# A change to a kernel

A Trainium2 kernel in Tile. Each change is traced through the code before it is run; then its result is given, and at the end why.

## The inputs

From the reference program:

~~~python
kernel_name = 'mk_prb_d1_jaxref_r4_ac90a2'
_drawn_inputs = setup_inputs
def setup_inputs(seed: int=0):
    np.random.seed(seed)
    _w = jnp.asarray
    def _L0_attn_setup():
        import jax, jax.numpy as jnp
        import numpy as np
        EMBED_DIM = 256
        NUM_HEADS = 16
        HEAD_DIM = EMBED_DIM // NUM_HEADS
        B, T = (2, 512)
        key = jax.random.key(seed)
        ks = jax.random.split(key, 7)
        s = 0.02
        return {'x': jax.random.normal(ks[0], (B, T, EMBED_DIM), dtype=jnp.float32), 'Wq': jax.random.normal(ks[1], (EMBED_DIM, EMBED_DIM), dtype=jnp.float32) * s, 'bq': jax.random.normal(ks[2], (EMBED_DIM,), dtype=jnp.float32) * s, 'Wkv': jax.random.normal(ks[3], (2 * HEAD_DIM, EMBED_DIM), dtype=jnp.float32) * s, 'bkv': jax.random.normal(ks[4], (2 * HEAD_DIM,), dtype=jnp.float32) * s, 'Wo': jax.random.normal(ks[5], (EMBED_DIM, EMBED_DIM), dtype=jnp.float32) * s, 'bo': jax.random.normal(ks[6], (EMBED_DIM,), dtype=jnp.float32) * s}
    _L0_attn_in = _L0_attn_setup()
    def _L0_ffn_setup():
        import jax, jax.numpy as jnp
        import numpy as np
        from jax import lax
        TOP_K = 1
        key = jax.random.key(seed)
        ks = jax.random.split(key, 9)
        B, N, C = (4, 512, 256)
        E, L, R = (6, 100, 16)
        return {'feats': jax.random.normal(ks[0], (B, N, C), jnp.float32), 'A': jax.random.normal(ks[1], (E, L, R), jnp.float32) * 0.05, 'B': jax.random.normal(ks[2], (E, R, C), jnp.float32) * 0.05, 'w_gate': jax.random.normal(ks[3], (C, E), jnp.float32) * 0.02, 'wt_w': jax.random.normal(ks[4], (C, C), jnp.float32) * (1.0 / np.sqrt(C)), 'wt_b': jax.random.normal(ks[5], (C,), jnp.float32) * 0.01, 'wd_w': jax.random.normal(ks[6], (C, C), jnp.float32) * (1.0 / np.sqrt(C)), 'wd_b': jax.random.normal(ks[7], (C,), jnp.float32) * 0.01, 'scale': jnp.full((1,), 0.001, jnp.float32)}
    _L0_ffn_in = _L0_ffn_setup()
    _d = {'L0_attn_x': _L0_attn_in['x'], 'L0_attn_Wq': _L0_attn_in['Wq'], 'L0_attn_bq': _L0_attn_in['bq'], 'L0_attn_Wkv': _L0_attn_in['Wkv'], 'L0_attn_bkv': _L0_attn_in['bkv'], 'L0_attn_Wo': _L0_attn_in['Wo'], 'L0_attn_bo': _L0_attn_in['bo'], 'L0_ffn_A': _L0_ffn_in['A'], 'L0_ffn_B': _L0_ffn_in['B'], 'L0_ffn_w_gate': _L0_ffn_in['w_gate'], 'L0_ffn_wt_w': _L0_ffn_in['wt_w'], 'L0_ffn_wt_b': _L0_ffn_in['wt_b'], 'L0_ffn_wd_w': _L0_ffn_in['wd_w'], 'L0_ffn_wd_b': _L0_ffn_in['wd_b'], 'L0_ffn_scale': _L0_ffn_in['scale']}
    _x0 = _d['L0_attn_x']
    _d['L0_attn_x'] = jax.random.normal(jax.random.fold_in(jax.random.key(seed), 1), (16, 512, 256), dtype=_x0.dtype)
    del _x0
    return _d
def setup_inputs(seed=0):
    import zlib
    import numpy as np
    out = dict(_drawn_inputs(seed))
    spreads = {}
    factors = {'L0_attn_Wq': 8.0,
     'L0_attn_bq': 8.0,
     'L0_attn_Wkv': 8.0,
     'L0_attn_bkv': 8.0,
     'L0_attn_Wo': 8.0,
     'L0_attn_bo': 5.436,
     'L0_ffn_A': 8.0,
     'L0_ffn_B': 8.0,
     'L0_ffn_w_gate': 8.0,
     'L0_ffn_wt_w': 8.0,
     'L0_ffn_wt_b': 8.0,
     'L0_ffn_wd_w': 8.0,
     'L0_ffn_wd_b': 8.0}
    for name, (base, spread) in spreads.items():
        noise = np.random.default_rng([zlib.crc32(name.encode()), seed]).standard_normal(out[name].shape)
        drawn = base * np.exp(spread * noise) if base else spread * noise
        out[name] = jnp.asarray(drawn.astype(out[name].dtype))
    for name, factor in factors.items():
        out[name] = (out[name] * factor).astype(out[name].dtype)
    return out
~~~

## The kernel

This version passes the check below.

~~~python
from contextlib import ExitStack
import concourse.bass as bass
import concourse.tile as tile
from concourse import bass_isa, mybir
from concourse.masks import make_identity
from concourse._compat import with_exitstack
F32 = mybir.dt.float32
FR = mybir.dt.float32r
BF = mybir.dt.bfloat16
AF = mybir.ActivationFunctionType
ALU = mybir.AluOpType
AX = mybir.AxisListType
PSUM = bass.MemoryType.PSUM
DRAM = bass.MemoryType.DRAM
NEG = -3.0e38
EXP_ZERO = -87.33654475
LOG_EPS = -15.942385152878742
@with_exitstack
def tile_kernel(ctx, tc, x, Wq, bq, Wkv, bkv, Wo, bo, A, B, w_gate, wt_w, wt_b, wd_w, wd_b, scale, out):
    nc = tc.nc
    ctx.enter_context(tc.manual_schedule())
    NB, T, C = x.shape
    E, L, R = A.shape
    H, D = 16, 16
    ER = E * R
    KR = 7 * D
    KS = KR + 3
    NU = ER + 2
    NM = C + 2
    NE = C + E + 2 * D
    HT = T // 2
    SL = 32
    nc.scalar.preload_act_table_set("natural_log_exp_and_others")
    const = ctx.enter_context(tc.tile_pool(name="const", bufs=1))
    dram = ctx.enter_context(tc.tile_pool(name="dram", bufs=3, space=DRAM))
    sb1 = ctx.enter_context(tc.tile_pool(name="sb1", bufs=1))
    sb2 = ctx.enter_context(tc.tile_pool(name="sb2", bufs=2))
    sb3 = ctx.enter_context(tc.tile_pool(name="sb3", bufs=3))
    ps_s = ctx.enter_context(tc.tile_pool(name="ps_s", bufs=2, space=PSUM))
    ps_o = ctx.enter_context(tc.tile_pool(name="ps_o", bufs=1, space=PSUM))
    ps_m = ctx.enter_context(tc.tile_pool(name="ps_m", bufs=3, space=PSUM))
    def bank(name):
        return ps_m.tile([128, 512], F32, tag="m", name=name)
    def mm3(ps, a, b, first=True, last=True):
        (a1, a2), (b1, b2) = a, b
        nc.tensor.matmul(ps, a1, b1, start=first, stop=False)
        nc.tensor.matmul(ps, a1, b2, start=False, stop=False)
        nc.tensor.matmul(ps, a2, b1, start=False, stop=last)
    def split(eng, p1, p2, src):
        eng.tensor_scalar(p1, src, 1.0, 0.0, ALU.mult, ALU.add)
        eng.tensor_tensor(p2, src, p1.bitcast(F32), ALU.subtract)
    def split3(parts, src, tmp):
        g = nc.gpsimd
        g.tensor_scalar(parts[:, 0], src, 1.0, 0.0, ALU.mult, ALU.add)
        g.tensor_tensor(tmp, src, parts[:, 0], ALU.subtract)
        g.tensor_scalar(parts[:, 1], tmp, 1.0, 0.0, ALU.mult, ALU.add)
        g.tensor_tensor(parts[:, 2], tmp, parts[:, 1], ALU.subtract)
    def at(pair, *idx):
        return (pair[0][idx], pair[1][idx])
    ALL = slice(None)
    def cols(t, n=128):
        return slice(t * n, t * n + n)
    scr = [sb3.tile([128, 2, 2, C], F32, tag="P", bufs=4, name=f"scr{i}") for i in range(4)]
    def load(shape, src, name, t=None):
        if t is None:
            t = const.tile(shape, F32, name=name)
        nc.sync.dma_start(t, src)
        return t
    xts = {}
    def load_x(b):
        xts[b] = sb2.tile([128, 4, C], F32, tag="xt", name=f"xt{b}")
        nc.sync.dma_start(xts[b], x[b].rearrange("(q p) c -> p q c", p=128))
    load_x(0)
    wq_s = load(None, Wq.rearrange("(j p) c -> p j c", p=128), None, scr[0][:, 0])
    bq_s = load([128, 2], bq.rearrange("(j p) -> p j", p=128), "bq_s")
    wd_s = load(None, wd_w.rearrange("(j p) c -> p j c", p=128), None, scr[0][:, 1])
    sc_s = load([128, 1], scale.unsqueeze(0).to_broadcast([128, 1]), "sc_s")
    wkv_s = load([2 * D, C], Wkv, "wkv_s")
    e1f = scr[3].rearrange("p a b c -> p (a b c)")[:, 0 : 2 * NE].rearrange("p (k e) -> p k e", k=2)
    nc.sync.dma_start(e1f[:, :, C : C + E], w_gate.rearrange("(k p) e -> p k e", p=128))
    kvb_s = load([128, 1, 2 * D], bkv.unsqueeze(0).unsqueeze(0).to_broadcast([128, 1, 2 * D]), "kvb_s")
    b_s = load([ER, C], B.rearrange("e r c -> (e r) c"), "b_s")
    a_s = load([L, E, R], A.rearrange("e l r -> l e r"), "a_s")
    wt_s = load(None, wt_w.rearrange("(j p) c -> p j c", p=128), None, scr[1][:, 0])
    yT = const.tile([128, 2, NU], F32, name="yT")
    mrow = const.tile([1, NM], F32, name="mrow")
    nc.sync.dma_start(mrow[:, 0:C], wd_b.unsqueeze(0))
    wo_s = load(None, Wo.rearrange("(j p) c -> p j c", p=128), None, scr[1][:, 1])
    bo_s = load([1, C], bo.unsqueeze(0), "bo_s")
    ident = const.tile([128, 128], F32, name="ident")
    make_identity(nc, ident)
    ident_b = const.tile([128, 128], BF, name="ident_b")
    nc.vector.tensor_copy(ident_b, ident)
    def fr_pair(shape, name):
        return (const.tile(shape, FR, name=name + "1"), const.tile(shape, FR, name=name + "2"))
    def tsplit(pair, src):
        nc.scalar.copy(pair[0], src)
        nc.vector.tensor_tensor(pair[1], src, pair[0].bitcast(F32), ALU.subtract)
    wq = fr_pair([128, 2, C], "wq")
    bqs = const.tile([128, 2], F32, name="bqs")
    desc = const.tile([128, 1, E], F32, name="desc")
    mlo = const.tile([128, 1], F32, name="mlo")
    mhi = const.tile([128, 1], F32, name="mhi")
    zw = fr_pair([128, 2, ER], "zw")
    bT = const.tile([128, 2, ER], F32, name="bT")
    e1w = fr_pair([128, 2, NE], "e1w")
    wo = fr_pair([128, 2, C], "wo")
    aT = fr_pair([ER, L], "aT")
    gw = fr_pair([L, NU], "gw")
    mw = fr_pair([NU, NM], "mw")
    bo3 = const.tile([3, C], BF, name="bo3")
    one3 = const.tile([3, 128], BF, name="one3")
    NK = 3
    kst = [const.tile([128, T + HT], BF, name=f"kst{i}") for i in range(NK)]
    vts = [const.tile([128, 4, 3 * D], F32, name=f"vt{i}") for i in range(NK)]
    def prep_q():
        for ck in range(2):
            p = bank(f"pwq{ck}")
            for j in range(2):
                nc.tensor.transpose(p[:, cols(j)], wq_s[:, j, cols(ck)], ident)
            tsplit(at(wq, ALL, ck), p[:, 0:C])
        nc.vector.tensor_scalar(bqs, bq_s, 0.25, None, ALU.mult)
    def prep_e():
        for ck in range(2):
            p = bank(f"pwd{ck}")
            for j in range(2):
                nc.tensor.transpose(p[:, cols(j)], wd_s[:, j, cols(ck)], ident)
            nc.tensor.transpose(p[:, C : C + 2 * D], wkv_s[:, cols(ck)], ident[: 2 * D, : 2 * D])
            nc.vector.tensor_scalar(e1f[:, ck, 0:C], p[:, 0:C], sc_s, None, ALU.mult)
            nc.scalar.copy(e1f[:, ck, C + E : NE], p[:, C : C + 2 * D])
        split(nc.vector, e1w[0], e1w[1], e1f)
    def prep_kv():
        for i in range(NK):
            nc.gpsimd.memset(kst[i][96:128], 1.0)
            nc.gpsimd.memset(vts[i], 1.0)
        for e in range(E):
            nc.gpsimd.memset(desc[:, :, e : e + 1], float(E - e))
        iv = ident.rearrange("p (j e d) -> p e j d", e=2, d=16)
        nc.vector.tensor_reduce(mlo, iv[:, 0], AX.XY, ALU.add)
        nc.vector.tensor_reduce(mhi, iv[:, 1], AX.XY, ALU.add)
    def prep_z():
        p = bank("pzw")
        for ck in range(2):
            nc.tensor.transpose(p[:, ck * ER : ck * ER + ER], b_s[:, cols(ck)], ident[:ER, :ER])
        for ck in range(2):
            tsplit(at(zw, ALL, ck), p[:, ck * ER : ck * ER + ER])
        nc.scalar.copy(bT.rearrange("p k e -> p (k e)"), p[:, 0 : 2 * ER])
        p = bank("paT")
        av = a_s.rearrange("l e r -> l (e r)")
        nc.tensor.transpose(p[:ER, :L], av, ident[:L, :L])
        tsplit(aT, p[:ER, :L])
        gf = const.tile([L, NU], F32, name="gf")
        nc.vector.tensor_copy(gf[:, 0:ER], av)
        nc.vector.memset(gf[:, ER:NU], 1.0)
        nc.vector.memset(gf[0:1, 0 : ER + 1], 0.0)
        split(nc.vector, gw[0], gw[1], gf)
    def prep_m():
        wtT = scr[2][:, 1]
        for ck in range(2):
            p = bank(f"pwt{ck}")
            for j in range(2):
                nc.tensor.transpose(p[:, cols(j)], wt_s[:, j, cols(ck)], ident)
            nc.scalar.copy(wtT[:, ck], p[:, 0:C])
        nc.vector.memset(yT, 0.0)
        nc.sync.dma_start(yT[:, :, ER : ER + 1], wt_b.rearrange("(j p o) -> p j o", p=128, o=1))
        for dk in range(2):
            p = bank(f"pyT{dk}")
            for ck in range(2):
                nc.tensor.matmul(p[:, 0:ER], wtT[:, ck, cols(dk)], bT[:, ck], start=ck == 0, stop=ck == 1)
            nc.scalar.copy(yT[:, dk, 0:ER], p[:, 0:ER])
        selr = const.tile([1, NU], F32, name="selr")
        nc.vector.memset(selr, 0.0)
        nc.vector.memset(selr[:, ER + 1 : NU], 1.0)
        nc.vector.tensor_scalar(mrow[:, 0:C], mrow[:, 0:C], sc_s[0:1], None, ALU.mult)
        nc.vector.memset(mrow[:, C:NM], 1.0)
        p = bank("pmw")
        for dk in range(2):
            nc.tensor.matmul(p[:NU, 0:C], yT[:, dk], e1f[:, dk, 0:C], start=dk == 0, stop=False)
        nc.tensor.matmul(p[:NU, 0:C], selr, mrow[:, 0:C], start=False, stop=True)
        p2 = bank("pmw2")
        nc.tensor.matmul(p2[:NU, 0:2], selr, mrow[:, C:NM], start=True, stop=True)
        mwf = scr[3].rearrange("p a b c -> p (a b c)")[:NU, 2 * NE : 2 * NE + NM]
        nc.scalar.copy(mwf[:, 0:C], p[:NU, 0:C])
        nc.scalar.copy(mwf[:, C:NM], p2[:NU, 0:2])
        split(nc.vector, mw[0], mw[1], mwf)
    def prep_o():
        wop = scr[2][:, 0].rearrange("p a (b c) -> p a b c", b=2)
        for j in range(2):
            for eo in range(2):
                nc.vector.tensor_copy(
                    wop[:, j].rearrange("p t (j e d) -> p t j e d", e=2, d=16)[:, :, :, eo, :],
                    wo_s[:, j].rearrange("p (t e j d) -> p t e j d", t=2, e=2, d=16)[:, :, eo],
                )
        for t in range(2):
            p = bank(f"pwo{t}")
            for j in range(2):
                nc.tensor.transpose(p[:, cols(j)], wop[:, j, t], ident)
            tsplit(at(wo, ALL, t), p[:, 0:C])
        bop = const.tile([1, 3, C], BF, name="bop")
        split3(bop, bo_s, bo_s)
        nc.sync.dma_start(bo3, bop)
        nc.vector.memset(one3, 1.0)
    class Batch:
        def __init__(self, b):
            self.b = b
            self.qst = {}
            self.M = {}
            self.ps = {}
            self.P_ = {}
            self.os = {}
            self.O = {}
        def tile(self, pool, shape, dt, tag, **kw):
            return pool.tile(shape, dt, tag=tag, name=f"{tag}_{self.b}", **kw)
        def stats(self, half):
            if half == 0:
                self.xt = xts.pop(self.b)
                self.st = self.tile(sb2, [128, 4, 6], F32, "st")
                self.mv = self.tile(sb2, [128, 4, 2], F32, "mv")
            for t in (2 * half, 2 * half + 1):
                nc.vector.bn_stats(self.st[:, t], self.xt[:, t])
                nc.vector.bn_aggr(self.mv[:, t], self.st[:, t])
            if half == 1:
                self.ve = self.tile(sb2, [128, 4], F32, "ve")
                nc.vector.tensor_scalar(self.ve, self.mv[:, :, 1], 1e-5, None, ALU.add)
        def lnexp(self):
            self.r0 = self.tile(sb2, [128, 4], F32, "r0")
            nc.scalar.activation(self.r0, self.ve, AF.Ln)
            nc.scalar.activation(self.r0, self.r0, AF.Exp, scale=-0.5)
        def norm(self):
            v = nc.vector
            nt = self.tile(sb2, [128, 4], F32, "nt")
            v.tensor_tensor(nt, self.r0, self.r0, ALU.mult)
            v.tensor_tensor(nt, nt, self.ve, ALU.mult)
            v.tensor_scalar(nt, nt, -0.5, 1.5, ALU.mult, ALU.add)
            rs = self.tile(sb2, [128, 4], F32, "rs")
            v.tensor_tensor(rs, self.r0, nt, ALU.mult)
            self.nm = self.tile(sb2, [128, 4], F32, "nmr")
            v.scalar_tensor_tensor(self.nm, self.mv[:, :, 0], -1.0, rs, ALU.mult, ALU.mult)
            self.r1 = self.tile(sb2, [128, 4], F32, "r1")
            v.tensor_scalar(self.r1, rs, 1.0, None, ALU.add)
            self.xn = self.tile(sb1, [128, 4, C], F32, "xn")
            for t in range(4):
                v.tensor_scalar(self.xn[:, t], self.xt[:, t], self.mv[:, t, 0:1], rs[:, t : t + 1], ALU.subtract, ALU.mult)
        def resid(self):
            self.w = self.tile(sb3, [128, 4, C], F32, "w", bufs=4)
            for t in range(4):
                nc.gpsimd.tensor_scalar(
                    self.w[:, t], self.xt[:, t], self.r1[:, t : t + 1], self.nm[:, t : t + 1], ALU.mult, ALU.add
                )
        def trans(self, ck):
            if ck == 0:
                self.X = (self.tile(sb1, [128, 2, T], FR, "X1"), self.tile(sb1, [128, 2, T], FR, "X2"))
            self.p = bank(f"pt{self.b}_{ck}")
            for t in range(4):
                nc.tensor.transpose(self.p[:, cols(t)], self.xn[:, t, cols(ck)], ident)
        def trans_ev(self, ck):
            nc.scalar.copy(self.X[0][:, ck], self.p)
            nc.vector.tensor_tensor(self.X[1][:, ck], self.p, self.X[0][:, ck].bitcast(F32), ALU.subtract)
        def q(self, j):
            if j == 0:
                self.qs = self.tile(sb1, [128, 2, 3, T], BF, "qs")
                self.dq = self.tile(dram, [3, D, H, T], BF, "dq")
            self.p = bank(f"pq{self.b}_{j}")
            for ck in range(2):
                mm3(self.p, at(wq, ALL, ck, cols(j)), at(self.X, ALL, ck), ck == 0, ck == 1)
        def q_ev(self, j):
            self.qf = self.tile(sb2, [128, T], F32, "qf")
            nc.scalar.activation(self.qf, self.p, AF.Identity, bias=bqs[:, j : j + 1], scale=0.25)
            split3(self.qs[:, j], self.qf, self.qf)
        def q_out(self, j):
            for a in range(3):
                nc.sync.dma_start(self.dq[a, :, 8 * j : 8 * j + 8].rearrange("d h t -> h d t"), self.qs[:, j, a])
        def q_in(self, f):
            qst = sb3.tile([128, H, HT], BF, tag="qst", name=f"qst{self.b}_{f}")
            self.qst[f] = qst
            src = self.dq[:, :, :, cols(f, HT)]
            nc.sync.dma_start(
                qst[0:96], src.rearrange("a d h t -> (a d h) t").unsqueeze(0).to_broadcast([2, 3 * D * H, HT])
            )
            nc.sync.dma_start(qst[96:112], src[0])
        def e(self, t):
            if t == 0:
                self.e1 = self.tile(sb2, [128, 4, NE], F32, "e1")
            self.p = bank(f"pe{self.b}_{t}")
            for ck in range(2):
                mm3(self.p[:, 0:NE], at(self.X, ALL, ck, cols(t)), at(e1w, ALL, ck), ck == 0, ck == 1)
        def e_ev(self, t):
            nc.scalar.copy(self.e1[:, t], self.p[:, 0:NE])
        def kv(self):
            v = nc.vector
            self.vt = vts[self.b % NK]
            kc = C + E
            v.tensor_tensor(
                self.vt[:, :, D : 2 * D], self.e1[:, :, kc + D : NE], kvb_s[:, :, D:].to_broadcast([128, 4, D]), ALU.add
            )
            kk = self.tile(sb2, [128, 6, D], F32, "kk")
            v.tensor_tensor(kk[:, 0:4], self.e1[:, :, kc : kc + D], kvb_s[:, :, 0:D].to_broadcast([128, 4, D]), ALU.add)
            v.tensor_tensor(kk[:, 4:6], kk[:, 0:2], kk[:, 2:4], ALU.subtract)
            self.kp = kp = self.tile(sb2, [128, 6, 7, D], BF, "kp")
            bc = [128, 6, 3, D]
            v.tensor_copy(kp[:, :, 0:3], kk.unsqueeze(2).to_broadcast(bc))
            v.tensor_tensor(kk, kk, kp[:, :, 0], ALU.subtract)
            v.tensor_copy(kp[:, :, 3:6], kk.unsqueeze(2).to_broadcast(bc))
            v.tensor_tensor(kp[:, :, 6], kk, kp[:, :, 3], ALU.subtract)
        def gate(self):
            v = nc.vector
            lg = self.e1[:, :, C : C + E]
            mx = self.tile(sb2, [128, 4, 1], F32, "mx")
            v.tensor_reduce(mx, lg, AX.X, ALU.max)
            oh = self.tile(sb2, [128, 4, E], F32, "oh")
            v.tensor_tensor(oh, lg, mx.to_broadcast([128, 4, E]), ALU.is_ge)
            v.tensor_tensor(oh, oh, desc.to_broadcast([128, 4, E]), ALU.mult)
            v.tensor_reduce(mx, oh, AX.X, ALU.max)
            self.oh = self.tile(sb2, [128, 4, E + 1, R], BF, "ohb")
            nc.gpsimd.memset(self.oh[:, :, E], 1.0)
            bc = [128, 4, E, R]
            v.tensor_tensor(
                self.oh[:, :, 0:E], oh.unsqueeze(3).to_broadcast(bc), mx.unsqueeze(3).to_broadcast(bc), ALU.is_equal
            )
        def ks(self, i):
            self.kst = kst[self.b % NK]
            c0, n = ((0, 4), (4, 2))[i]
            self.p = bank(f"pk{self.b}_{i}")
            for t in range(n):
                nc.tensor.matmul(
                    self.p[:KR, cols(t)], self.kp[:, c0 + t].rearrange("p a d -> p (a d)"), ident_b, start=True, stop=True
                )
        def ks_ev(self, i):
            c0, n = ((0, 4), (4, 2))[i]
            nc.scalar.copy(self.kst[0:KR, c0 * 128 : (c0 + n) * 128], self.p[:KR, 0 : n * 128])
        def mask(self):
            self.p = bank(f"pm{self.b}")
            for t in range(4):
                nc.tensor.matmul(
                    self.p[:112, cols(t)], self.oh[:, t].rearrange("p e r -> p (e r)"), ident_b, start=True, stop=True
                )
        def mask_ev(self):
            self.mk = self.tile(sb2, [112, T], F32, "mk")
            nc.scalar.copy(self.mk, self.p[:112])
        def z(self):
            self.p = bank(f"pz{self.b}")
            for ck in range(2):
                mm3(self.p[:ER], at(zw, ALL, ck), at(self.X, ALL, ck), ck == 0, ck == 1)
        def pair(self, n, name):
            return (
                self.tile(sb1, [n, T], FR, "F1"),
                self.tile(sb1, [n, T], FR, "F2"),
            )
        def z_ev(self):
            zm = self.tile(sb1, [ER, T], F32, "zu")
            nc.vector.tensor_tensor(zm, self.p[:ER], self.mk[:ER], ALU.mult)
            self.Z = self.pair(ER, "Z")
            split(nc.gpsimd, self.Z[0], self.Z[1], zm)
        def s(self):
            self.p = bank(f"pS{self.b}")
            mm3(self.p[:L], aT, self.Z)
        def s_ev(self):
            self.fs = self.tile(sb1, [L, T], F32, "fs")
            nc.scalar.copy(self.fs, self.p[:L])
        def s_max(self):
            fm = self.tile(sb1, [L, T], F32, "fm")
            nc.gpsimd.partition_all_reduce(fm, self.fs, L, bass_isa.ReduceOp.max)
            nc.gpsimd.tensor_tensor(self.fs, self.fs, fm, ALU.subtract)
        def s_exp(self):
            nc.scalar.activation(self.fs, self.fs, AF.Exp, scale=0.0625)
        def p_split(self):
            self.P = self.pair(L, "P")
            split(nc.gpsimd, self.P[0], self.P[1], self.fs)
        def g(self):
            self.p = bank(f"pG{self.b}")
            mm3(self.p[:NU], gw, self.P)
        def g_ev(self):
            u = self.tile(sb1, [NU, T], F32, "zu")
            nc.vector.tensor_tensor(u, self.p[:NU], self.mk[:NU], ALU.mult)
            self.U = self.pair(NU, "U")
            split(nc.gpsimd, self.U[0], self.U[1], u)
        def m(self, t):
            if t == 0:
                self.dl = self.tile(sb1, [128, 4, C], F32, "dl")
                self.rd = self.tile(sb2, [128, 4], F32, "rd")
            self.p = bank(f"pM{self.b}_{t}")
            mm3(self.p[:, 0:NM], at(self.U, ALL, cols(t)), mw)
        def m_ev(self, t):
            nc.vector.reciprocal(self.rd[:, t : t + 1], self.p[:, C : C + 1])
            nc.vector.scalar_tensor_tensor(
                self.dl[:, t], self.p[:, 0:C], self.rd[:, t : t + 1], self.e1[:, t, 0:C], ALU.mult, ALU.add
            )
        def fin(self):
            g1 = self.tile(sb1, [128, 4, C], F32, "g1")
            nc.vector.tensor_scalar(g1, self.dl, EXP_ZERO, LOG_EPS - EXP_ZERO, ALU.is_lt, ALU.mult)
            nc.vector.scalar_tensor_tensor(self.w, self.dl, EXP_ZERO, self.w, ALU.max, ALU.add)
            nc.gpsimd.tensor_tensor(self.w, self.w, g1, ALU.add)
        def amax(self, n):
            g, h = n // H, n % H
            if h == 0:
                self.M[g] = self.tile(sb2, [128, H], F32, "M")
            p = bank(f"pA{self.b}_{n}")
            nc.tensor.matmul(p, self.qst[g // 2][0:KR, h, cols(g % 2)], self.kst[0:KR, HT:], start=True, stop=True)
            rl = self.tile(sb3, [128, HT], F32, "rl")
            nc.scalar.activation(rl, p[:, HT:], AF.Relu)
            jk = self.tile(sb3, [128, HT], BF, "jk")
            nc.vector.tensor_tensor_reduce(jk, p[:, 0:HT], rl, 1.0, NEG, ALU.add, ALU.max, accum_out=self.M[g][:, h : h + 1])
        def m_split(self, g):
            self.mp = self.tile(sb2, [128, 3, H], BF, "mp")
            M = self.M.pop(g)
            nc.gpsimd.tensor_scalar(M, M, -1.0, 0.0, ALU.mult, ALU.add)
            split3(self.mp, M, M)
        def m_trans(self, g):
            self.p = bank(f"pMt{self.b}_{g}")
            nc.tensor.matmul(self.p[: 3 * H, 0:128], self.mp.rearrange("p a h -> p (a h)"), ident_b, start=True, stop=True)
        def m_rows(self, g):
            mt = self.tile(sb2, [3 * H, 128], BF, "mt")
            nc.scalar.copy(mt, self.p[: 3 * H, 0:128])
            for a in range(3):
                nc.sync.dma_start(self.qst[g // 2][KR + a : KR + a + 1, :, cols(g % 2)], mt[a * H : a * H + H])
        def score(self, k):
            g, c, i = k // 8, k % 8 // 2, k % 2
            p = self.ps[k] = ps_s.tile([128, 2, T], F32, tag="s", name=f"ps{self.b}_{k}")
            for n in range(2):
                hp = 4 * (g % 2) + 2 * i + n
                nc.tensor.matmul(
                    p[:, n], self.kst[0:KS, cols(c)], self.qst[g // 2][0:KS, :, cols(hp, 32)], start=True, stop=True
                )
        def exp(self, k):
            P = self.P_[k] = sb3.tile([128, 2, T], F32, tag="P", bufs=4, name=f"P{self.b}_{k}")
            nc.scalar.activation(P, self.ps.pop(k), AF.Exp)
        def pv(self, u):
            g, c = u // 4, u % 4
            if c == 0:
                self.po = ps_o.tile([128, T], F32, tag="o", name=f"po{self.b}_{g}")
            lv = self.vt[:, c, D : 3 * D] if g % 2 == 0 else self.vt[:, c, 0 : 2 * D]
            for j in range(4):
                nc.tensor.matmul(self.po[32 * j : 32 * j + 32], lv, self.P_[2 * u + j // 2][:, j % 2], start=c == 0, stop=c == 3)
            del self.P_[2 * u], self.P_[2 * u + 1]
        def o_ev(self, g):
            o = self.os[g] = sb3.tile([128, T], F32, tag="os", name=f"os{self.b}_{g}")
            nc.vector.tensor_copy(o.rearrange("p (t h) -> p h t", h=H), self.po.rearrange("p (h t) -> p h t", h=H))
        def den(self, i):
            self.dr = self.tile(dram, [4, 2, T], F32, "dr")
            self.dc = self.tile(sb2, [128, 32], F32, "dc")
            nc.sync.dma_start(self.dc[0:64], self.os[2 * i][16:128:32])
            nc.sync.dma_start(self.dc[64:128], self.os[2 * i + 1][0:128:32])
        def num(self, i):
            self.a = self.tile(sb2, [128, T], F32, "ao")
            nc.gpsimd.tensor_scalar(self.a, self.os[2 * i + 1], mhi, 0.0, ALU.mult, ALU.add)
            nc.vector.scalar_tensor_tensor(self.a, self.os[2 * i], mlo, self.a, ALU.mult, ALU.add)
        def rec(self, i):
            nc.vector.reciprocal(self.dc, self.dc)
        def den_out(self, i):
            nc.sync.dma_start(self.dr[:, 0], self.dc[0:64])
            nc.sync.dma_start(self.dr[:, 1], self.dc[64:128])
        def den_in(self, i):
            self.rb = self.tile(sb2, [128, T], F32, "rb")
            nc.sync.dma_start(self.rb, self.dr.rearrange("j e t -> (j e) t").unsqueeze(1).to_broadcast([8, 16, T]))
        def quot(self, i):
            nc.gpsimd.tensor_tensor(self.a, self.a, self.rb, ALU.mult)
        def o_split(self, i):
            self.O[i] = (self.tile(sb1, [128, T], FR, f"O1{i}"), self.tile(sb1, [128, T], FR, f"O2{i}"))
            split(nc.gpsimd, self.O[i][0], self.O[i][1], self.a)
        def wo(self, t2):
            if t2 == 0:
                self.y = self.tile(sb1, [128, 4, C], F32, "y")
            self.p = bank(f"py{self.b}_{t2}")
            for k in range(2):
                pk = self.p[:, cols(k, C)]
                for i in range(2):
                    mm3(pk, at(self.O[i], ALL, cols(2 * t2 + k)), at(wo, ALL, i), i == 0, False)
                nc.tensor.matmul(pk, one3, bo3, start=False, stop=True)
        def wo_ev(self, t2):
            two = slice(2 * t2, 2 * t2 + 2)
            nc.vector.tensor_tensor(
                self.y[:, two].rearrange("p a c -> p (a c)"), self.p, self.w[:, two].rearrange("p a c -> p (a c)"), ALU.add
            )
        def store(self):
            nc.sync.dma_start(out[self.b].rearrange("(q p) c -> p q c", p=128), self.y)
    plan = {}
    def put(slot, name, *args):
        plan.setdefault(slot, []).append((name, args))
    put(-68, "stats", 0)
    put(-67, "stats", 1)
    put(-66, "lnexp")
    put(-65, "norm")
    put(-64, "resid")
    for ck in range(2):
        put(-60 + ck, "trans", ck)
        put(-59 + ck, "trans_ev", ck)
    for j in range(2):
        put(-57 + 2 * j, "q", j)
        put(-56 + 2 * j, "q_ev", j)
        put(-53 + 2 * j, "q_out", j)
        put(-26 + 16 * j, "q_in", j)
    for t, sl in enumerate((-53, -51, -47, -46)):
        put(sl, "e", t)
        put(sl + 1, "e_ev", t)
    put(-44, "kv")
    put(-43, "gate")
    put(-41, "ks", 0)
    put(-40, "ks_ev", 0)
    put(-40, "ks", 1)
    put(-39, "ks_ev", 1)
    put(-39, "mask")
    put(-38, "mask_ev")
    put(-37, "z")
    put(-36, "z_ev")
    put(-33, "s")
    put(-32, "s_ev")
    put(-31, "s_max")
    put(-27, "s_exp")
    put(-26, "p_split")
    put(-23, "g")
    put(-22, "g_ev")
    for t in range(4):
        put(-13 + t, "m", t)
        put(-12 + t, "m_ev", t)
    put(-7, "fin")
    LEAD = 15
    for n in range(64):
        put(n // 2 - LEAD, "amax", n)
    for g in range(4):
        put(8 * g + 8 - LEAD, "m_split", g)
        put(8 * g + 9 - LEAD, "m_trans", g)
        put(8 * g + 10 - LEAD, "m_rows", g)
    for g in range(4):
        put(8 * g + 8, "o_ev", g)
    for i in range(2):
        s0 = 16 * i + 17
        put(s0, "den", i)
        put(s0 + 1, "num", i)
        put(s0 + 2, "rec", i)
        put(s0 + 3, "den_out", i)
        put(s0 + 5, "den_in", i)
        put(s0 + 7, "quot", i)
        put(s0 + 8, "o_split", i)
    for t2 in range(2):
        put(46 + 2 * t2, "wo", t2)
        put(47 + 2 * t2, "wo_ev", t2)
    put(50, "store")
    first, last = min(plan), max(plan)
    once = {-68: [prep_q], -61: [prep_e], -54: [prep_kv], -45: [prep_z], -38: [prep_o], -36: [prep_m]}
    bs = {}
    for s in range(first, SL * (NB - 1) + last + 1):
        for f in once.get(s, []):
            f()
        if s % SL == 0 and 3 <= s // SL + 3 < NB:
            pass
        b, k = s // SL, s % SL
        if 0 <= s + 1 < SL * NB:
            bs[(s + 1) // SL].score((s + 1) % SL)
        if 0 <= s < SL * NB:
            bs[b].exp(k)
        if s % 2 == 0 and 0 < s <= SL * NB:
            bs[(s - 1) // SL].pv((s - 2) % SL // 2)
        for b in range(NB):
            r = s - SL * b
            if r == first and b not in bs:
                bs[b] = Batch(b)
            if b > 0 and r == first - 4:
                load_x(b)
            for name, args in plan.get(r, []):
                getattr(bs[b], name)(*args)
_INS = [
    "L0_attn_x", "L0_attn_Wq", "L0_attn_bq", "L0_attn_Wkv", "L0_attn_bkv", "L0_attn_Wo", "L0_attn_bo",
    "L0_ffn_A", "L0_ffn_B", "L0_ffn_w_gate", "L0_ffn_wt_w", "L0_ffn_wt_b", "L0_ffn_wd_w", "L0_ffn_wd_b", "L0_ffn_scale",
]
def kernel(**inputs):
    import numpy as _np
    import concourse.bacc as _bacc
    from concourse.bass_utils import run_bass_kernel_spmd as _run
    nc = _bacc.Bacc("TRN2", target_bir_lowering=False, num_devices=1)
    arrays, args = {}, []
    for name in _INS:
        a = _np.ascontiguousarray(inputs[name])
        arrays[f"in_{name}"] = a
        args.append(nc.dram_tensor(f"in_{name}", a.shape, mybir.dt.from_np(a.dtype), kind="ExternalInput").ap())
    shape = inputs["L0_attn_x"].shape
    args.append(nc.dram_tensor("out_0", shape, F32, kind="ExternalOutput").ap())
    with tile.TileContext(nc) as tc:
        tile_kernel(tc, *args)
    r = _run(nc, [arrays], core_ids=[0])
    return r.results[0]["out_0"]
~~~

## The check

Each version is built for the chip and then run in the instruction-level simulator with its race detector on. The run must end, and the outputs must be finite and agree with the reference within bounds. A version can fail by a data race, a semaphore race, a deadlock, NaN or inf, wrong values, a read of memory that it has not written, or a refusal by the build. The simulator fills memory that was never written with NaN and refuses most reads of bytes that still belong to an earlier tile. Tile gives a tile its slot at its first write; tiles of one tag take their slots in the order in which the code first writes them, while other ready work may be reordered; a deadlock over slots is found when the kernel is built.

## Change 1, to the kernel above

~~~diff
--- before.py
+++ after.py
@@ -36,9 +36,9 @@
     sb1 = ctx.enter_context(tc.tile_pool(name="sb1", bufs=1))
     sb2 = ctx.enter_context(tc.tile_pool(name="sb2", bufs=2))
     sb3 = ctx.enter_context(tc.tile_pool(name="sb3", bufs=3))
-    ps_s = ctx.enter_context(tc.tile_pool(name="ps_s", bufs=2, space=PSUM))
+    ps_s = ctx.enter_context(tc.tile_pool(name="ps_s", bufs=3, space=PSUM))
     ps_o = ctx.enter_context(tc.tile_pool(name="ps_o", bufs=1, space=PSUM))
-    ps_m = ctx.enter_context(tc.tile_pool(name="ps_m", bufs=3, space=PSUM))
+    ps_m = ctx.enter_context(tc.tile_pool(name="ps_m", bufs=1, space=PSUM))
     def bank(name):
         return ps_m.tile([128, 512], F32, tag="m", name=name)
     def mm3(ps, a, b, first=True, last=True):
@@ -204,7 +204,7 @@
         def __init__(self, b):
             self.b = b
             self.qst = {}
-            self.M = {}
+            self.pA = {}
             self.ps = {}
             self.P_ = {}
             self.os = {}
@@ -242,7 +242,7 @@
             for t in range(4):
                 v.tensor_scalar(self.xn[:, t], self.xt[:, t], self.mv[:, t, 0:1], rs[:, t : t + 1], ALU.subtract, ALU.mult)
         def resid(self):
-            self.w = self.tile(sb3, [128, 4, C], F32, "w", bufs=4)
+            self.w = self.tile(sb3, [128, 4, C], F32, "w", bufs=3)
             for t in range(4):
                 nc.gpsimd.tensor_scalar(
                     self.w[:, t], self.xt[:, t], self.r1[:, t : t + 1], self.nm[:, t : t + 1], ALU.mult, ALU.add
@@ -266,6 +266,7 @@
         def q_ev(self, j):
             self.qf = self.tile(sb2, [128, T], F32, "qf")
             nc.scalar.activation(self.qf, self.p, AF.Identity, bias=bqs[:, j : j + 1], scale=0.25)
+        def q_split(self, j):
             split3(self.qs[:, j], self.qf, self.qf)
         def q_out(self, j):
             for a in range(3):
@@ -285,7 +286,7 @@
             for ck in range(2):
                 mm3(self.p[:, 0:NE], at(self.X, ALL, ck, cols(t)), at(e1w, ALL, ck), ck == 0, ck == 1)
         def e_ev(self, t):
-            nc.scalar.copy(self.e1[:, t], self.p[:, 0:NE])
+            nc.vector.tensor_copy(self.e1[:, t], self.p[:, 0:NE])
         def kv(self):
             v = nc.vector
             self.vt = vts[self.b % NK]
@@ -327,7 +328,7 @@
                 )
         def ks_ev(self, i):
             c0, n = ((0, 4), (4, 2))[i]
-            nc.scalar.copy(self.kst[0:KR, c0 * 128 : (c0 + n) * 128], self.p[:KR, 0 : n * 128])
+            nc.vector.tensor_copy(self.kst[0:KR, c0 * 128 : (c0 + n) * 128], self.p[:KR, 0 : n * 128])
         def mask(self):
             self.p = bank(f"pm{self.b}")
             for t in range(4):
@@ -336,7 +337,7 @@
                 )
         def mask_ev(self):
             self.mk = self.tile(sb2, [112, T], F32, "mk")
-            nc.scalar.copy(self.mk, self.p[:112])
+            nc.vector.tensor_copy(self.mk, self.p[:112])
         def z(self):
             self.p = bank(f"pz{self.b}")
             for ck in range(2):
@@ -347,10 +348,11 @@
                 self.tile(sb1, [n, T], FR, "F2"),
             )
         def z_ev(self):
-            zm = self.tile(sb1, [ER, T], F32, "zu")
-            nc.vector.tensor_tensor(zm, self.p[:ER], self.mk[:ER], ALU.mult)
+            self.zm = self.tile(sb1, [ER, T], F32, "zu")
+            nc.vector.tensor_tensor(self.zm, self.p[:ER], self.mk[:ER], ALU.mult)
+        def z_split(self):
             self.Z = self.pair(ER, "Z")
-            split(nc.gpsimd, self.Z[0], self.Z[1], zm)
+            split(nc.gpsimd, self.Z[0], self.Z[1], self.zm)
         def s(self):
             self.p = bank(f"pS{self.b}")
             mm3(self.p[:L], aT, self.Z)
@@ -370,45 +372,60 @@
             self.p = bank(f"pG{self.b}")
             mm3(self.p[:NU], gw, self.P)
         def g_ev(self):
-            u = self.tile(sb1, [NU, T], F32, "zu")
-            nc.vector.tensor_tensor(u, self.p[:NU], self.mk[:NU], ALU.mult)
+            self.u = self.tile(sb1, [NU, T], F32, "zu")
+            nc.vector.tensor_tensor(self.u, self.p[:NU], self.mk[:NU], ALU.mult)
+        def u_split(self):
             self.U = self.pair(NU, "U")
-            split(nc.gpsimd, self.U[0], self.U[1], u)
-        def m(self, t):
+            split(nc.gpsimd, self.U[0], self.U[1], self.u)
+        def d(self, t):
             if t == 0:
                 self.dl = self.tile(sb1, [128, 4, C], F32, "dl")
                 self.rd = self.tile(sb2, [128, 4], F32, "rd")
             self.p = bank(f"pM{self.b}_{t}")
             mm3(self.p[:, 0:NM], at(self.U, ALL, cols(t)), mw)
-        def m_ev(self, t):
+        def d_ev(self, t):
             nc.vector.reciprocal(self.rd[:, t : t + 1], self.p[:, C : C + 1])
             nc.vector.scalar_tensor_tensor(
                 self.dl[:, t], self.p[:, 0:C], self.rd[:, t : t + 1], self.e1[:, t, 0:C], ALU.mult, ALU.add
             )
         def fin(self):
-            g1 = self.tile(sb1, [128, 4, C], F32, "g1")
-            nc.vector.tensor_scalar(g1, self.dl, EXP_ZERO, LOG_EPS - EXP_ZERO, ALU.is_lt, ALU.mult)
+            self.g1 = self.tile(sb1, [128, 4, C], F32, "g1")
+            nc.vector.tensor_scalar(self.g1, self.dl, EXP_ZERO, LOG_EPS - EXP_ZERO, ALU.is_lt, ALU.mult)
             nc.vector.scalar_tensor_tensor(self.w, self.dl, EXP_ZERO, self.w, ALU.max, ALU.add)
-            nc.gpsimd.tensor_tensor(self.w, self.w, g1, ALU.add)
-        def amax(self, n):
-            g, h = n // H, n % H
-            if h == 0:
-                self.M[g] = self.tile(sb2, [128, H], F32, "M")
-            p = bank(f"pA{self.b}_{n}")
-            nc.tensor.matmul(p, self.qst[g // 2][0:KR, h, cols(g % 2)], self.kst[0:KR, HT:], start=True, stop=True)
-            rl = self.tile(sb3, [128, HT], F32, "rl")
-            nc.scalar.activation(rl, p[:, HT:], AF.Relu)
-            jk = self.tile(sb3, [128, HT], BF, "jk")
-            nc.vector.tensor_tensor_reduce(jk, p[:, 0:HT], rl, 1.0, NEG, ALU.add, ALU.max, accum_out=self.M[g][:, h : h + 1])
+        def fin2(self):
+            nc.gpsimd.tensor_tensor(self.w, self.w, self.g1, ALU.add)
+        def amax(self, k):
+            p = self.pA[k] = ps_s.tile([128, 2, T], F32, tag="s", name=f"pA{self.b}_{k}")
+            for n in range(2):
+                g, h = k // 8, (2 * k + n) % H
+                nc.tensor.matmul(
+                    p[:, n], self.qst[g // 2][0:KR, h, cols(g % 2)], self.kst[0:KR, HT:], start=True, stop=True
+                )
+        def amax_ev(self, k):
+            g = k // 8
+            if k % 8 == 0:
+                self.M = self.tile(sb2, [128, H], F32, "M")
+            p = self.pA.pop(k)
+            rl = self.tile(sb3, [128, 2, HT], F32, "rl")
+            nc.scalar.activation(rl, p[:, :, HT:], AF.Relu)
+            for n in range(2):
+                h = (2 * k + n) % H
+                jk = self.tile(sb3, [128, HT], BF, "jk")
+                nc.vector.tensor_tensor_reduce(
+                    jk, p[:, n, 0:HT], rl[:, n], 1.0, NEG, ALU.add, ALU.max, accum_out=self.M[:, h : h + 1]
+                )
         def m_split(self, g):
-            self.mp = self.tile(sb2, [128, 3, H], BF, "mp")
-            M = self.M.pop(g)
-            nc.gpsimd.tensor_scalar(M, M, -1.0, 0.0, ALU.mult, ALU.add)
-            split3(self.mp, M, M)
-        def m_trans(self, g):
+            v, M = nc.vector, self.M
+            self.mp = mp = self.tile(sb2, [128, 3, H], BF, "mp")
+            v.tensor_scalar(M, M, -1.0, None, ALU.mult)
+            v.tensor_copy(mp[:, 0], M)
+            v.tensor_tensor(M, M, mp[:, 0], ALU.subtract)
+            v.tensor_copy(mp[:, 1], M)
+            v.tensor_tensor(mp[:, 2], M, mp[:, 1], ALU.subtract)
+        def m(self, g):
             self.p = bank(f"pMt{self.b}_{g}")
             nc.tensor.matmul(self.p[: 3 * H, 0:128], self.mp.rearrange("p a h -> p (a h)"), ident_b, start=True, stop=True)
-        def m_rows(self, g):
+        def m_ev(self, g):
             mt = self.tile(sb2, [3 * H, 128], BF, "mt")
             nc.scalar.copy(mt, self.p[: 3 * H, 0:128])
             for a in range(3):
@@ -442,7 +459,7 @@
             nc.sync.dma_start(self.dc[64:128], self.os[2 * i + 1][0:128:32])
         def num(self, i):
             self.a = self.tile(sb2, [128, T], F32, "ao")
-            nc.gpsimd.tensor_scalar(self.a, self.os[2 * i + 1], mhi, 0.0, ALU.mult, ALU.add)
+            nc.vector.tensor_scalar(self.a, self.os[2 * i + 1], mhi, None, ALU.mult)
             nc.vector.scalar_tensor_tensor(self.a, self.os[2 * i], mlo, self.a, ALU.mult, ALU.add)
         def rec(self, i):
             nc.vector.reciprocal(self.dc, self.dc)
@@ -473,55 +490,47 @@
             )
         def store(self):
             nc.sync.dma_start(out[self.b].rearrange("(q p) c -> p q c", p=128), self.y)
-    plan = {}
+    plan, pieces = {}, {}
     def put(slot, name, *args):
         plan.setdefault(slot, []).append((name, args))
-    put(-68, "stats", 0)
-    put(-67, "stats", 1)
-    put(-66, "lnexp")
-    put(-65, "norm")
-    put(-64, "resid")
-    for ck in range(2):
-        put(-60 + ck, "trans", ck)
-        put(-59 + ck, "trans_ev", ck)
-    for j in range(2):
-        put(-57 + 2 * j, "q", j)
-        put(-56 + 2 * j, "q_ev", j)
-        put(-53 + 2 * j, "q_out", j)
-        put(-26 + 16 * j, "q_in", j)
-    for t, sl in enumerate((-53, -51, -47, -46)):
-        put(sl, "e", t)
-        put(sl + 1, "e_ev", t)
-    put(-44, "kv")
-    put(-43, "gate")
-    put(-41, "ks", 0)
-    put(-40, "ks_ev", 0)
-    put(-40, "ks", 1)
-    put(-39, "ks_ev", 1)
-    put(-39, "mask")
-    put(-38, "mask_ev")
-    put(-37, "z")
-    put(-36, "z_ev")
-    put(-33, "s")
-    put(-32, "s_ev")
-    put(-31, "s_max")
-    put(-27, "s_exp")
-    put(-26, "p_split")
-    put(-23, "g")
-    put(-22, "g_ev")
-    for t in range(4):
-        put(-13 + t, "m", t)
-        put(-12 + t, "m_ev", t)
-    put(-7, "fin")
-    LEAD = 15
-    for n in range(64):
-        put(n // 2 - LEAD, "amax", n)
+    def piece(slot, name, *args):
+        pieces.setdefault(slot, []).append((name, args))
+        put(slot + 1, name + "_ev", *args)
+    LEAD = 16
     for g in range(4):
         put(8 * g + 8 - LEAD, "m_split", g)
-        put(8 * g + 9 - LEAD, "m_trans", g)
-        put(8 * g + 10 - LEAD, "m_rows", g)
-    for g in range(4):
-        put(8 * g + 8, "o_ev", g)
+        piece(8 * g + 9 - LEAD, "m", g)
+    put(-72, "stats", 0)
+    put(-71, "stats", 1)
+    put(-70, "lnexp")
+    put(-69, "norm")
+    for ck, sl in enumerate((-67, -66)):
+        piece(sl, "trans", ck)
+    for j, sl in enumerate((-64, -61)):
+        piece(sl, "q", j)
+        put(sl + 2, "q_split", j)
+        put(sl + 6, "q_out", j)
+        put(-26 + 16 * j, "q_in", j)
+    for t, sl in enumerate((-59, -57, -54, -52)):
+        piece(sl, "e", t)
+    put(-50, "kv")
+    put(-49, "gate")
+    piece(-48, "ks", 0)
+    piece(-46, "ks", 1)
+    piece(-45, "mask")
+    piece(-42, "z")
+    put(-40, "z_split")
+    piece(-36, "s")
+    put(-34, "s_max")
+    put(-30, "s_exp")
+    put(-29, "p_split")
+    piece(-24, "g")
+    put(-22, "u_split")
+    put(-21, "resid")
+    for t, sl in enumerate((-18, -17, -12, -11)):
+        piece(sl, "d", t)
+    put(-9, "fin")
+    put(-7, "fin2")
     for i in range(2):
         s0 = 16 * i + 17
         put(s0, "den", i)
@@ -529,27 +538,18 @@
         put(s0 + 2, "rec", i)
         put(s0 + 3, "den_out", i)
         put(s0 + 5, "den_in", i)
-        put(s0 + 7, "quot", i)
-        put(s0 + 8, "o_split", i)
-    for t2 in range(2):
-        put(46 + 2 * t2, "wo", t2)
-        put(47 + 2 * t2, "wo_ev", t2)
-    put(50, "store")
+    for i, s0 in enumerate((27, 40)):
+        put(s0, "quot", i)
+        put(s0 + 1, "o_split", i)
+    for t2, sl in enumerate((45, 56)):
+        piece(sl, "wo", t2)
+    put(58, "store")
     first, last = min(plan), max(plan)
-    once = {-68: [prep_q], -61: [prep_e], -54: [prep_kv], -45: [prep_z], -38: [prep_o], -36: [prep_m]}
+    once = {-72: [prep_q], -65: [prep_e], -58: [prep_kv], -50: [prep_z], -44: [prep_o], -40: [prep_m]}
     bs = {}
     for s in range(first, SL * (NB - 1) + last + 1):
         for f in once.get(s, []):
             f()
-        if s % SL == 0 and 3 <= s // SL + 3 < NB:
-            pass
-        b, k = s // SL, s % SL
-        if 0 <= s + 1 < SL * NB:
-            bs[(s + 1) // SL].score((s + 1) % SL)
-        if 0 <= s < SL * NB:
-            bs[b].exp(k)
-        if s % 2 == 0 and 0 < s <= SL * NB:
-            bs[(s - 1) // SL].pv((s - 2) % SL // 2)
         for b in range(NB):
             r = s - SL * b
             if r == first and b not in bs:
@@ -557,6 +557,29 @@
             if b > 0 and r == first - 4:
                 load_x(b)
             for name, args in plan.get(r, []):
+                if name.endswith("_ev"):
+                    getattr(bs[b], name)(*args)
+        k = s - 1 + LEAD
+        if 0 <= k < SL * NB:
+            bs[k // SL].amax_ev(k % SL)
+        if 0 <= s < SL * NB:
+            bs[s // SL].exp(s % SL)
+        for b in range(NB):
+            r = s - SL * b
+            for name, args in plan.get(r, []):
+                if not name.endswith("_ev"):
+                    getattr(bs[b], name)(*args)
+        if 0 <= s + 1 < SL * NB:
+            bs[(s + 1) // SL].score((s + 1) % SL)
+        if s % 2 == 0 and 0 < s <= SL * NB:
+            bs[(s - 1) // SL].pv((s - 2) % SL // 2)
+            if s % 8 == 0:
+                bs[(s - 1) // SL].o_ev((s - 8) % SL // 8)
+        k = s + LEAD
+        if 0 <= k < SL * NB:
+            bs[k // SL].amax(k % SL)
+        for b in range(NB):
+            for name, args in pieces.get(s - SL * b, []):
                 getattr(bs[b], name)(*args)
 _INS = [
     "L0_attn_x", "L0_attn_Wq", "L0_attn_bq", "L0_attn_Wkv", "L0_attn_bkv", "L0_attn_Wo", "L0_attn_bo",
~~~

### Trace

1. Hunks in order.
- Pools: `ps_s` goes to 3 bufs and `ps_m` to 1.
- `Batch`: `self.M` becomes one tile, and `self.pA` is a new dict.
- `resid`: tag `w` goes from 4 bufs to 3.
- `q_split`, `z_split`, `u_split` and `fin2` are cut out of their parents.
- `e_ev`, `ks_ev` and `mask_ev` move from ScalarE to VectorE.
- The old `m` becomes `d`.
- `amax` now fills a two-bank tile of tag `s`, read by `amax_ev`. Tag `rl` doubles in width.
- `m_split` moves to VectorE. `m_trans`/`m_rows` become `m`/`m_ev`.
- `num` uses VectorE for its first product.
- All slots change, with a helper `piece` that puts `_ev` one slot later. `once` moves to -72, -65, -58, -50, -44, -40.
- The loop body becomes: once, `_ev`, `amax_ev`, `exp`, other steps, `score`, `pv`, `o_ev`, `amax`, pieces.

2. PSUM space. A tag `s` tile is [128,2,512] F32, 4 KiB or two banks, so 3 bufs take 6 banks. `ps_o` takes 1 and `ps_m` 1, giving 8 of 8. It fits. In SBUF, `rl` grows 1 KiB × 3 and `w` shrinks 4 KiB, so the total falls.

3. Tag `s` rotation. At slot s the live tiles are pA(s+15) and ps(s). `amax_ev` and `exp` read both before `score(s+1)` and `amax(s+16)` write new ones. Two are live after each slot and three exist. First trip: `amax(0)` at -16, read at -15. `score(0)` is at -1. Middle: at s=10, pA 25 and ps 10 leave, then ps 11 and pA 26 come. Last: k stops at `SL * NB`. No pile-up.

4. Can two pieces meet in one slot of the single `m` bank? Modulo 32 they are:
- `m` 25, 1, 9, 17
- `trans` 29, 30
- `q` 0, 3
- `e` 5, 7, 10, 12
- `ks` 16, 18
- `mask` 19
- `z` 22
- `s` 28
- `g` 8
- `d` 14, 15, 20, 21
- `wo` 13, 24

All 24 differ, and each is evacuated by the `_ev` phase before the next slot's pieces. Batches therefore do not collide with one another.

5. Lifetimes at distance 32.
- `w`: -21 to 57, b+3 writes at 75.
- `xt`: load at -76, `resid` at -21, b+2 loads at -12.
- `F1`/`F2`: Z -40 to -36, P -29 to -24, U -22 to -11, next Z at -8.
- `zu`: -41/-40 and -23/-22, next at -9.
- `X1`: -66 to -42, next at -34.
- `O10`: 28 to 56, next at 60.
- `y`: 46 to 58, next at 78.
- `e1`: -58 to -10, b+2 at 6.

Each closes on its own numbers.

6. Data order of the new maxima. For group g the last `amax_ev`, k = 8g+7, runs at slot 8g-8, ahead of `m_split` in that slot. `m` is at 8g-7, `m_ev` at 8g-6, and `score(8g)` is issued at 8g-1. `q_in` at -26 and -10 precedes `amax` at -16 and 0. `M` gets all 16 columns, h = (2k+n)%16. Values hold.

7. Operands. `tensor_tensor_reduce` has one PSUM input, `p[:, n, 0:HT]`, and one in SBUF, `rl`, which fits the Trainium skill's PSUM page: a VectorE instruction takes at most one tensor input from PSUM. The three VectorE evacuations write SBUF. `mhi` is a [128,1] scalar. All legal.

8. `once` functions also call `bank`, and they run first in the slot, before the `_ev` phase. Which piece is unevacuated then?
- -72, `prep_q`: nothing before it.
- -58, `prep_kv`: no bank.
- -50, `prep_z`: last piece is `e` at -52, read at -51. Clear.
- -40, `prep_m`: `z` at -42, read at -41. Clear.
- -65, `prep_e`: `trans(1)` was written at -66, and its `trans_ev(1)` is in slot -65, after `prep_e`.
- -44, `prep_o`: `mask` was written at -45, and `mask_ev` comes after `prep_o` in slot -44.

9. Follow slot -65. TensorE: `pt0_1` transposes, then the transposes into `pwd0`. The one `m` slot belongs to `pt0_1` until both readers in `trans_ev(1)` finish: `nc.scalar.copy(self.X[0][:, ck], self.p)` and the VectorE subtract. VectorE order as written: `prep_e`'s `nc.vector.tensor_scalar(e1f[:, ck, 0:C], p[:, 0:C], ...)`, reading `pwd0`, precedes the subtract. ScalarE order: `nc.scalar.copy(e1f[:, ck, C + E : NE], ...)`, reading `pwd0`, precedes the copy to `X[0]`. So `pwd0` waits for `trans_ev(1)`, which sits behind readers of `pwd0` on both strict-FIFO queues. That is a closed cycle if each engine keeps the written order.

10. Does slot -44 repeat it? `pwo0` waits for `mask_ev`, now on VectorE. On VectorE, `tsplit`'s subtract for `pwo0` is written earlier. The same cycle stands.

11. `prep_m` opens `pmw2` while `pmw` is unread. The ScalarE copy of `p` comes ahead of the copy of `p2`, and depends only on matmuls already issued. The wait ends, so this is no cycle.

12. Could reordering rescue slot -65? The check allows ready work to move, and `trans_ev(1)` is ready. But the kernel enters `tc.manual_schedule()`, and its slot tables make sense only if written order per engine is kept. What that call does is not printed. With the former `bufs=3`, two other banks would have absorbed both preparations. With one, nothing does.

13. Weighing. Shapes, operands, lifetimes and values close. The unresolved place is the single `m` bank requested by `prep_e` at -65, and again by `prep_o` at -44, ahead of the evacuation it needs. Under written order this is certain and is met at build time, before any value is produced. Only a scheduler that lifts `trans_ev(1)` over `prep_e` would let it through. The forecast is a slot deadlock.

Verdict before the run: it deadlocks (chance of passing: 36 in 100).

### Result

The version deadlocked.

~~~text
DeadlockException: Deadlock detected!
Tile pwd0_198 (needed by I-199, InstMatmult from kernel.py::127) is waiting for a slot of tag 'm' of pool 'ps_m' (bufs=1); all of that tag's slots are held by pt0_1_193.
If the tiles on a line above must be live at the same time, raise bufs= for their tag or give some of them another tag.
  line 600, in kernel: with tile.TileContext(nc) as tc:
~~~

## Trying a fix

Steps 8 to 10 found it: `pwd0` from `prep_e` at -65 waits for `pt0_1`, sole holder of tag `m` (`bufs=1`); `prep_o` at -44 repeats it. Each preparation needs a slot after the evacuation, so -64 and -43. `prep_m`'s early `pmw2` is also reordered.

~~~diff
--- before.py
+++ after.py
@@ -178,8 +178,8 @@
             nc.tensor.matmul(p[:NU, 0:C], yT[:, dk], e1f[:, dk, 0:C], start=dk == 0, stop=False)
         nc.tensor.matmul(p[:NU, 0:C], selr, mrow[:, 0:C], start=False, stop=True)
+        mwf = scr[3].rearrange("p a b c -> p (a b c)")[:NU, 2 * NE : 2 * NE + NM]
+        nc.scalar.copy(mwf[:, 0:C], p[:NU, 0:C])
         p2 = bank("pmw2")
         nc.tensor.matmul(p2[:NU, 0:2], selr, mrow[:, C:NM], start=True, stop=True)
-        mwf = scr[3].rearrange("p a b c -> p (a b c)")[:NU, 2 * NE : 2 * NE + NM]
-        nc.scalar.copy(mwf[:, 0:C], p[:NU, 0:C])
         nc.scalar.copy(mwf[:, C:NM], p2[:NU, 0:2])
         split(nc.vector, mw[0], mw[1], mwf)
@@ -546,5 +546,5 @@
     put(58, "store")
     first, last = min(plan), max(plan)
-    once = {-72: [prep_q], -65: [prep_e], -58: [prep_kv], -50: [prep_z], -44: [prep_o], -40: [prep_m]}
+    once = {-72: [prep_q], -64: [prep_e], -58: [prep_kv], -50: [prep_z], -43: [prep_o], -40: [prep_m]}
     bs = {}
     for s in range(first, SL * (NB - 1) + last + 1):
~~~

At -64 `trans_ev(1)` has run at -65 and `q` comes only at the slot's end; at -43 `mask_ev` has run at -44 and `z` comes at -42. `e1w` is still ready for `e` at -59, and `wo` for 45. The bank pieces stay on 24 distinct slots modulo 32. The remaining risk is a second fault that the build error hid, such as wrong values; the lifetimes recounted show none. Chance of passing: 88 in 100.

The patched version passed the check.

The run confirms that slots -64 and -43 avoid a slot deadlock and that values agree; it is no run on a chip. The patch cures the fault and keeps the whole change: it moves two preparations one slot later and, in `prep_m`, writes the copy out of `pmw` before `pmw2` is opened, which step 11 did not call for. Neither the `prep_o` move nor the `pmw2` hunk was tested alone. For `prep_e`, slot -62 is clear as well: `q_ev(0)` is at -63 and `e` starts at -59.

## Why change 1 failed

The deciding rule is that a slot is reused only after its holder's readers; it comes from the message and the stated slot rule. With each engine's written order kept, those readers cannot stand behind readers of the tile that waits. The kernel before the change also had preparations ahead of an evacuation, for example `prep_o` before `mask_ev` at -38, but `ps_m` then had three banks, which absorbed them.

On a chip. The build stops while the instructions are being ordered, so no program exists and nothing reaches a chip.

The trace in hindsight. Steps 8 and 9 decided it, and they hold. Step 1 is wrong that "All slots change": `q_in` stays at -26 and -10, and `den`, `num`, `rec`, `den_out`, `den_in` and `o_ev` keep their slots too. Step 12 left open what `tc.manual_schedule()` does, since that code is not printed; the result settles that `trans_ev(1)` was not lifted over `prep_e`. Step 10's second cycle, `pwo0` against `mask_ev` at slot -44, was not reached by any run; the patched version lacks it, because `prep_o` is at -43 there. Step 11's view of `pmw` and `pmw2` is tested neither by the failure, which stops earlier, nor by the patched version, which reads `pmw` before it opens `pmw2`.

To carry over. When a change cuts the buffers of a tag in a manually scheduled kernel, list every tile of that tag in written order, one-time preparations included. Then check that no reader or writer of the tile whose slot is taken over waits for, or is written on its engine behind, an instruction that waits, directly or through others, for the new tile or its slot.
